# A change to a kernel

A Trainium2 kernel in raw Bass. Each change is traced through the code before it is run; then its result is given, and at the end why.

## The inputs

From the reference program:

~~~python
kernel_name = 'mk_xattn_ffn_d2_seqx_r4_843b65'
~~~

The reference program's inputs, by name, type and shape:

~~~text
x: float32 [2, 512, 256]
ctx_1024: float32 [2, 1024, 256]
fside_Bx16xSxS2_0: float32 [2, 16, 512, 1024]
fside_SxS2_0: float32 [512, 1024]
mask_1x1xSxS2_bk1: bool [1, 1, 512, 1024]
mask_BxS2_bf0: bool [2, 1024]
L0_xattn_Wq: float32 [256, 256]
L0_xattn_bq: float32 [256]
L0_xattn_Wk: float32 [256, 256]
L0_xattn_bk: float32 [256]
L0_xattn_Wv: float32 [256, 256]
L0_xattn_bv: float32 [256]
L0_xattn_Wo: float32 [256, 256]
L0_xattn_bo: float32 [256]
L0_ffn_router_w: float32 [256, 8]
L0_ffn_w0_kernel: float32 [8, 256, 1368]
L0_ffn_w1_kernel: float32 [8, 256, 1368]
L0_ffn_wo_kernel: float32 [8, 1368, 256]
L1_xattn_Wq: float32 [256, 256]
L1_xattn_bq: float32 [256]
L1_xattn_Wk: float32 [256, 256]
L1_xattn_bk: float32 [256]
L1_xattn_Wv: float32 [256, 256]
L1_xattn_bv: float32 [256]
L1_xattn_Wo: float32 [256, 256]
L1_xattn_bo: float32 [256]
L1_ffn_conf_w: float32 [8, 256]
L1_ffn_conf_b: float32 [8]
L1_ffn_gate_w: float32 [8, 1024, 256]
L1_ffn_up_w: float32 [8, 1024, 256]
L1_ffn_down_w: float32 [8, 256, 1024]
L1_ffn_wealth: float32 [8]
~~~

## The kernel

This version passes the check below. Parts that the changes do not touch are left out, as marked.

~~~python
from contextlib import ExitStack, contextmanager
import concourse.bass as bass
from concourse import mybir
F32 = mybir.dt.float32
BF16 = mybir.dt.bfloat16
U8 = mybir.dt.uint8
U32 = mybir.dt.uint32
I32 = mybir.dt.int32
ALU = mybir.AluOpType
ACT = mybir.ActivationFunctionType
AX = mybir.AxisListType
P = 128
B, SQ, SK, D = 2, 512, 1024, 256
# ... lines 14 to 40 left out
class Prog:
# ... lines 42 to 56 left out
    def sb(self, ctx, name, shape, dt):
        return ctx.enter_context(self.nc.sbuf_tensor(name, shape, dt))
# ... lines 59 to 61 left out
        both = self.V[0][:].rearrange("p k h d -> p (k h d)").rearrange("p (i t n) -> p i t n", i=2, t=DT)
# ... lines 63 to 72 left out
    def banks(self, ctx, name, n):
        return ctx.enter_context(self.nc.psum_tensor(name, [P, n, 512], F32))
def identities(pr, pool, zero, done):
    nc = pr.nc
    nc.gpsimd.memset(pr.ident[:], 0.0).then_inc(zero, 1)
# ... lines 78 to 80 left out
    nc.gpsimd.affine_select(out=pr.ident[:], in_=pr.ident[:], compare_op=ALU.not_equal, fill=1.0,
# ... lines 82 to 85 left out
    nc.gpsimd.tensor_copy(pr.ident_bf[:], pr.ident[:]).then_inc(done, 1)
    for p in range(3):
        blk = slice(32 * p, 32 * p + 32)
        pool.wait_ge(done, 3 + p)
        nc.gpsimd.tensor_copy(pr.ident3[blk], pr.ident[blk, blk]).then_inc(done, 1)
    pool.wait_ge(done, 6)
def passed(eng, step):
    eng.sem_inc(step, 1)
class RowPass:
    def __init__(self, pr, c, l, m, tag):
        self.pr, self.l, self.m = pr, l, m
        self.junk = pr.sb(c, f"junk{tag}", [P, 2, 512], F32)
        self.ps = pr.banks(c, f"s_ps{tag}", 2)
        self.ready, self.done = pr.sem(f"s_ready{tag}"), pr.sem(f"mx_done{tag}")
        self.step = pr.sem(f"row_step{tag}")
    def scores(self, pe, jobs):
        for u, j in jobs:
# ... lines 103 to 105 left out
            pe.matmul(self.ps[:, j % 2], stack(self.pr.Q[b], MROW, i % 2, h, slice(qt * P, (qt + 1) * P)),
                      stack(self.pr.K[b], MROW, i % 2, h, slice(half * 512, (half + 1) * 512)),
                      start=True, stop=True).then_inc(self.ready, 1)
    def maxima(self, dve, jobs):
        mx = self.m.mx
        for u, j in jobs:
# ... lines 112 to 119 left out
            self.pr.nc.vector.tensor_tensor_reduce(out=self.junk[:, j % 2], in0=self.ps[:, j % 2],
# ... lines 121 to 124 left out
    after = [(u, j) for u in range(1, NU) for j in range(32)]
# ... lines 126 to 137 left out
class RowRing:
    BANKS = 3
    def __init__(self, pr, c, l, m, first, plan):
        self.pr, self.l, self.m, self.first = pr, l, m, first
        self.junk = pr.sb(c, f"junk{l}", [P, self.BANKS, 512], F32)
        self.ps = pr.banks(c, f"s_ps{l}", self.BANKS)
# ... lines 144 to 147 left out
        if first == 0:
            order += [("job", 0, j) for j in range(26)] + [("turn", 0, 0)]
            order += [("job", 0, j) for j in range(26, 32)] + [("turn", 0, 1)]
        for u in range(NU):
            for kt in range(KT):
                order += [("job", *x) for x in plan[u, kt][:3]]
                if u + 1 < NU and kt in TURN_AT:
                    order.append(("turn", u + 1, TURN_AT.index(kt)))
# ... lines 156 to 167 left out
    def scores(self, pe, jobs):
        for u, j in jobs:
# ... lines 170 to 172 left out
            pe.matmul(self.ps[:, self.bank("job", u, j)],
# ... lines 174 to 176 left out
    def maxima(self, dve, jobs):
        mx = self.m.mx
        for u, j in jobs:
# ... lines 180 to 186 left out
            self.pr.nc.vector.tensor_tensor_reduce(out=self.junk[:, self.bank("job", u, j)],
                                                   in0=self.ps[:, self.bank("job", u, j)],
# ... lines 189 to 200 left out
    def turn(self, pe, u, c2):
        pe.wait_ge(self.cut_done, (u - self.first) * 2 + c2 + 1)
        self.free(pe, "turn", u, c2)
        out = self.ps[:, self.bank("turn", u, c2)].bitcast(BF16)
        for q in range(2 * QT):
            mm = pe.transpose(out[STACK:ROWS, q * P:(q + 1) * P], self.m.mpart[:, c2, q], self.pr.ident_bf[:])
        mm.then_inc(self.turned, 1)
    def write(self, act, u, c2):
# ... lines 209 to 211 left out
        self.pr.nc.scalar.activation(rows.rearrange("p o h q -> p (o h q)"),
                                     self.ps[:, self.bank("turn", u, c2)].bitcast(BF16)[STACK:ROWS],
# ... lines 214 to 229 left out
class FirstMax:
    def __init__(self, pr, c, m):
        self.pr, self.m = pr, m
        self.ps = c.enter_context(pr.nc.psum_tensor("m_ps_first", [P, 1024], BF16))
# ... lines 234 to 241 left out
    def turn(self, pe, c2):
        pe.wait_ge(self.cut_done, c2 + 1)
        if c2:
            pe.wait_ge(self.row_done, 1)
        for q in range(2 * QT):
            mm = pe.transpose(self.ps[STACK:ROWS, q * P:(q + 1) * P], self.m.mpart[:, c2, q], self.pr.ident_bf[:])
        mm.then_inc(self.turned, 1)
    def write(self, act, c2):
        act.wait_ge(self.turned, c2 + 1)
        self.pr.nc.scalar.activation(self.pr.Q[0][STACK:ROWS, 0, 2 * c2:2 * c2 + 2].rearrange("p h q -> p (h q)"),
                                     self.ps[STACK:ROWS, :], ACT.Copy).then_inc(self.row_done, 1)
def opening(pr, m):
    nc, t = pr.nc, pr.t
    with pr.stage() as c:
# ... lines 256 to 273 left out
        row = RowPass(pr, c, 0, m, "_first")
        top = FirstMax(pr, c, m)
        top_f32 = top.ps[:].bitcast(F32)
        turned_w = pr.sb(c, "ahead_turned", [P, 2, 512], F32)
        ahead = RouterAhead(pr, c, 0, m, turned_w, row.ps[:, 0], top_f32[:, 64:72], top_f32)
# ... lines 279 to 285 left out
        s_rstd, s_y, s_tr, s_yT = (pr.sem(f"an0_{x}") for x in ("rstd_done", "y", "tr", "yT"))
        ready, hi_done, rest_done = pr.sem("kq_ready"), pr.sem("kq_hi_done"), pr.sem("kq_rest_done")
# ... lines 288 to 307 left out
        with nc.Block() as block:
            @block.sync
            def _(sp):
# ... lines 311 to 317 left out
                tokens(1)
                sp.wait_ge(const_done, 2)
                for b in range(B):
                    sp.dma_start(pr.K[b][STACK:ROWS].rearrange("p s h k -> p (s h) k"),
                                 const[:].unsqueeze(1).broadcast_to([4, 2 * HG, SK])).then_inc(const_in, 16)
                    sp.dma_start(pr.Q[b][PADROW:PADROW + 1].rearrange("p s h q -> p (s h) q"),
                                 const[1:2, 0:SQ].unsqueeze(1).broadcast_to([1, 2 * HG, SQ])).then_inc(const_in, 16)
                sp.wait_ge(ctx_in[1], 16)
                sp.dma_start(wv[:], t["wvT0"].rearrange("(t p) n -> p t n", p=P)).then_inc(wv_in, 16)
                sp.dma_start(m.bv[:], t["bv0"].partition_broadcast(P)).then_inc(wv_in, 16)
                sp.dma_start(mrow[:], t["mask"].rearrange("(t p) k -> p t k", p=P)).then_inc(m_in, 16)
                sp.dma_start(mcol[:], t["maskT"].rearrange("(t p) k -> p t k", p=P)).then_inc(m_in, 16)
                ahead.load_router(sp)
                def split_done(n):
                    sp.wait_ge(hi_done, n + 1)
                    sp.wait_ge(mid_done, n + 1)
                    sp.wait_ge(lo_done, n + 1)
                def k_out_of(i, b, last):
                    split_done(last)
                    keys_out(pr, sp, 0, [k_parts[:, p] for p in range(3)], k_out[i][b], i, b)
                def q_out_of(i, b, last):
# ... lines 339 to 350 stand in the diff
                k_stack(pr, sp, 0, 0, 1)
                sp.wait_ge(m.q_out[0][1], 48)
                q_stack(pr, sp, 0, 0, 1)
                for b in range(B):
                    k_out_of(1, b, 4)
                    q_out_of(1, b, 5)
                for b in range(B):
                    for i in (2, 3):
                        q_out_of(i, b, 6 + b)
                for b in range(B):
                    for i in (2, 3):
                        k_out_of(i, b, 9 + 2 * b)
                for i in range(NG):
                    for b in range(B):
                        sp.wait_ge(k_out[i][b], 48)
                        sp.wait_ge(m.q_out[i][b], 48)
            @block.gpsimd
            def _(pool):
                g = nc.gpsimd
                identities(pr, pool, id_zero, id_done)
                g.memset(const[:], 1.0).then_inc(const_done, 1)
                pool.wait_ge(const_done, 1)
                g.memset(const[0:1], 0.0).then_inc(const_done, 1)
                pool.wait_ge(wq_in, 48)
                g.tensor_scalar(bq[:], bq[:], 0.25, None, ALU.mult).then_inc(wq_done, 1)
                g.tensor_scalar(by_inner(wq[:]), by_head(wq_raw), 0.25, None, ALU.mult).then_inc(wq_done, 1)
                top.fill(pool)
                for b in range(B):
                    g.memset(pr.V[b][:], 1.0)
                def low(n):
                    if n < NA:
                        pool.wait_ge(rest_done, n + 1)
                    pool.wait_ge(mid_done, n + 1)
# ... lines 384 to 390 stand in the diff
                       allow_small_or_imprecise_dtypes=True)
                g.iota(pr.place[:], pattern=[[1, CAP]], base=0, channel_multiplier=0,
                       allow_small_or_imprecise_dtypes=True)
                for n in range(NA, NC):
                    pool.wait_ge(full_done, n - NA + 1)
                    pool.wait_ge(hi_done, n + 1)
                    pool.wait_ge(lo_done, n - 2)
                    g.tensor_tensor(rest[:, n % 3], full[:, n % 2], part(n, 0), ALU.subtract).then_inc(drest_done, 1)
                    if n > NA:
                        low(n - 1)
                    if n == NA + 2:
                        top.cut(pool, row, 0)
                low(NC - 1)
                pool.wait_ge(v_kept, NV // 2 - OWN)
                g.tensor_tensor(m.vals[:, OWN:NV // 2], m.vals[:, OWN:NV // 2],
                                m.bv[:].unsqueeze(1).broadcast_to([P, NV // 2 - OWN, D]), ALU.add).then_inc(v_sum, 1)
                top.cut(pool, row, 1)
                pool.wait_ge(v_sum, 1)
                ahead.finish(pool, 2)
            @block.tensor
            def _(pe):
                def cell(n, ks=range(DT)):
                    kind, dt, ch = cells[n]
                    w, src = (wk, ctxT) if kind == "k" else (wq, pr.yT)
                    for k in ks:
                        if k == 0:
# ... lines 417 to 424 left out
                            elif n >= NA + 3:
                                pe.wait_ge(full_done, n - 2 - NA)
                                pe.wait_ge(hi_done, n - 2)
# ... lines 428 to 431 left out
                def turn(half):
                    for j in range(2):
                        pe.wait_ge(s_y, 4 * half + 2 * j + 2)
                        if half:
                            pe.wait_ge(s_yT, j + 1)
                        for i in range(2):
                            for k in range(DT):
                                mm = pe.transpose(v_ps[:, j, (k * 2 + i) * P:(k * 2 + i + 1) * P],
                                                  pr.y[:, 4 * half + 2 * j + i, k * P:(k + 1) * P], pr.ident[:])
                        mm.then_inc(s_tr, 1)
# ... lines 442 to 448 left out
                    for k in range(DT):
                        mm = pe.matmul(v_ps[:, n % 2, 0:D], ctxT[:, k, n * P:(n + 1) * P], wv[:, k],
                                       start=(k == 0), stop=(k == DT - 1))
                    mm.then_inc(v_ready, 1)
                pe.wait_ge(id_done, 1)
                for n in range(24):
                    pe.transpose(kq_ps[:, 2, 0:P], pr.ident[:], pr.ident[:])
                cell(0)
                turn(0)
                cell(1)
                cell(2)
                turn(1)
                cell(3)
                cell(4)
                cell(5)
                cell(6)
                cell(7)
                pe.wait_ge(wv_in, 32)
                value(0)
                value(1)
                pe.wait_ge(id_zero, 3)
# ... lines 470 to 475 stand in the diff
                pe.wait_ge(ahead.wn_done, 1)
                pe.wait_ge(pr.load[0][0], 16 * N_DMA)
                for r in range(NC - NA):
                    jobs = jobs_of(r)
                    row.scores(pe, jobs[:2])
                    cell(NA + r, (0,))
                    row.scores(pe, jobs[2:4])
# ... lines 483 to 490 stand in the diff
                    value(2 * OWN + 2 * r)
                    row.scores(pe, jobs[1:])
                    value(2 * OWN + 2 * r + 1)
                    if r == 1:
                        top.turn(pe, 0)
                pe.wait_ge(pr.load[0][1], 16 * N_DMA)
                row.scores(pe, NEXT[:3])
                pe.wait_ge(hi_done, NA + 2)
                pe.wait_ge(full_done, 2)
                ahead.old_part(pe, range(4, 8), kq_ps[:, 0])
                top.turn(pe, 1)
                row.scores(pe, NEXT[3:])
                pe.wait_ge(full_done, 3)
                for n in range(2):
                    pe.matmul(kq_ps[:, 1, 0:D], pr.ident[:], ctxT[:, 0, 0:D], start=True, stop=True)
            @block.scalar
            def _(act):
                a = nc.scalar
                act.dma_start(wk_raw, t["wkT0"].rearrange("(t p) n -> p t n", p=P)).then_inc(wk_in, 16)
                bias_in(act, bk, t["bk0"], wk_in)
                for i in range(4):
# ... lines 512 to 517 stand in the diff
                    a.activation(root[:, h], var[:, h], ACT.Sqrt).then_inc(s_root, 1)
                def turned_out(j):
                    act.wait_ge(s_tr, j + 1)
                    a.activation(pr.yT[:, :, 2 * j * P:2 * (j + 1) * P],
                                 v_ps[:, j % 2].rearrange("p (k n) -> p k n", k=DT), ACT.Copy).then_inc(s_yT, 1)
                def high(n):
                    act.wait_ge(ready, n + 1)
                    if cells[n][0] == "q":
                        act.wait_ge(wq_done, 1)
                    a.activation(part(n, 0), kq_ps[:, n % 3], ACT.Identity, bias=bias(n)).then_inc(hi_done, 1)
                def whole(n):
                    if n >= NA + 2:
                        act.wait_ge(drest_done, n - NA - 1)
                    a.activation(full[:, n % 2], kq_ps[:, n % 3], ACT.Identity, bias=bias(n)).then_inc(full_done, 1)
                def middle(n):
                    if n < NA:
                        act.wait_ge(rest_done, n + 1)
                    else:
                        act.wait_ge(drest_done, n - NA + 1)
                    a.activation(part(n, 1), rest[:, n % 3], ACT.Copy).then_inc(mid_done, 1)
                act.wait_ge(wk_in, 48)
                a.activation(by_inner(wk[:]), by_head(wk_raw), ACT.Copy).then_inc(wk_done, 1)
# ... lines 540 to 561 left out
                ahead.keep_scalar(act)
# ... lines 563 to 568 left out
                for n in range(NA, NC):
# ... lines 570 to 574 left out
                    if n == NA + 2:
                        ahead.store_new(act)
                        ahead.store_old(act, range(0, 4), ahead.out_ps, 1)
# ... lines 578 to 584 left out
                ahead.store_old(act, range(4, 8), kq_ps[:, 0], 2)
                top.write(act, 1)
            @block.vector
            def _(dve):
# ... lines 589 to 616 left out
                def remainder(n):
                    dve.wait_ge(hi_done, n + 1)
# ... lines 619 to 638 left out
                ahead.centre(dve)
# ... lines 640 to 643 left out
                    value_out(n)
                for r in range(8):
                    row.maxima(dve, jobs_of(r))
                row.maxima(dve, NEXT)
class RouterAhead:
    def __init__(self, pr, c, l, m, junk, turn_ps, sum_ps, out_ps):
        self.pr, self.l, self.m = pr, l, m
        self.wo_T, self.bo_T = junk[:, 0], junk[:, 1, 0:DT * P]
        self.turn_ps, self.sum_ps, self.out_ps = turn_ps, sum_ps, out_ps
        self.bo_col = pr.sb(c, f"bo_col{l}", [P, DT], F32)
        self.out = pr.sb(c, f"ahead{l}", [P, 96], F32)
        self.std = pr.sb(c, f"std_old{l}", [P, NT], F32)
        self.rw_in, self.wt_in, self.bc_in = (pr.sem(f"{x}{l}") for x in ("rw_in", "wt_in", "bc_in"))
        self.sum_ready, self.wt_ready = pr.sem(f"rsum_{l}"), pr.sem(f"wt_ready{l}")
        self.old_ready, self.new_ready = pr.sem(f"ahead_old{l}"), pr.sem(f"ahead_new{l}")
        self.wc_done, self.wn_done, self.bn_done = (pr.sem(f"{x}{l}") for x in ("wc_done", "wn_done", "bn_done"))
        self.out_done, self.fin = pr.sem(f"ahead_out{l}"), pr.sem(f"ahead_fin{l}")
    def load_router(self, eng):
        t = self.pr.t
        eng.dma_start(self.pr.rw[:], t[("router", "confT")[self.l]].rearrange("(t p) e -> p t e", p=P)
                      ).then_inc(self.rw_in, 16)
# ... lines 665 to 670 stand in the diff
        pe.wait_ge(self.rw_in, 16)
        for k in range(DT):
            mm = pe.matmul(self.sum_ps, self.pr.ones[:], self.pr.rw[:, k], start=(k == 0), stop=(k == DT - 1))
        mm.then_inc(self.sum_ready, 1)
    def turn(self, pe):
        pe.wait_ge(self.wt_in, 16)
        for k in range(DT):
            for n in range(DT):
                mm = pe.transpose(self.turn_ps[:, (k * DT + n) * P:(k * DT + n + 1) * P],
                                  self.m.wo[:, k, n * P:(n + 1) * P], self.pr.ident[:])
        mm.then_inc(self.wt_ready, 1)
    def old_part(self, pe, tiles, ps):
        pr = self.pr
        pe.wait_ge(self.wc_done, 1)
        for g in tiles:
            for k in range(DT):
                mm = pe.matmul(ps[:, g * 8:(g + 1) * 8], pr.yT[:, k, g * P:(g + 1) * P], pr.wc[:, k],
                               start=(k == 0), stop=(k == DT - 1))
        mm.then_inc(self.old_ready, 1)
    def new_part(self, pe):
        pr = self.pr
        pe.wait_ge(self.wn_done, 1)
        for k in range(DT):
            for n in range(DT):
                pe.matmul(self.out_ps[:, 72 + 8 * k:80 + 8 * k], self.wo_T[:, (k * DT + n) * P:(k * DT + n + 1) * P],
                          pr.wc[:, n], start=(n == 0), stop=(n == DT - 1))
        pe.wait_ge(self.bn_done, DT)
        for n in range(DT):
            mm = pe.matmul(self.out_ps[:, 88:96], self.bo_T[:, n * P:(n + 1) * P], pr.wc[:, n],
                           start=(n == 0), stop=(n == DT - 1))
        mm.then_inc(self.new_ready, 1)
# ... lines 702 to 704 left out
        self.pr.nc.vector.scalar_tensor_tensor(out=self.pr.wc[:], in0=self.sum_ps.unsqueeze(1).broadcast_to([P, DT, 8]),
                                               scalar=-1.0 / D, in1=self.pr.rw[:],
                                               op0=ALU.mult, op1=ALU.add).then_inc(self.wc_done, 1)
    def keep(self, dve):
        dve.wait_ge(self.wt_ready, 1)
        self.pr.nc.vector.tensor_copy(self.wo_T, self.turn_ps).then_inc(self.wn_done, 1)
# ... lines 711 to 713 left out
    def spread(self, pool):
        pool.wait_ge(self.bc_in, 16 * DT)
        for n in range(DT):
            self.pr.nc.gpsimd.tensor_scalar(self.bo_T[:, n * P:(n + 1) * P], self.pr.ones[:], self.bo_col[:, n:n + 1],
                                            None, ALU.mult).then_inc(self.bn_done, 1)
    def store_old(self, act, tiles, ps, n):
        act.wait_ge(self.old_ready, n)
        at = slice(tiles[0] * 8, (tiles[-1] + 1) * 8)
        self.pr.nc.scalar.activation(self.out[:, at], ps[:, at], ACT.Copy).then_inc(self.out_done, 1)
# ... lines 723 to 740 left out
class NormSteps:
    def __init__(self, pr, c, tag):
        self.pr, self.tag = pr, tag
# ... lines 744 to 748 left out
        self.s_mv, self.s_rstd = (pr.sem(f"{tag}_{x}") for x in ("mv", "rstd"))
        self.s_y, self.s_tr, self.s_yT = (pr.sem(f"{tag}_{x}") for x in ("y", "tr", "yT"))
    def vector(self, dve):
        nc, pr = self.pr.nc, self.pr
# ... lines 753 to 758 left out
        nc, pr = self.pr.nc, self.pr
# ... lines 760 to 766 left out
        nc, pr = self.pr.nc, self.pr
# ... lines 768 to 780 left out
        nc, pr = self.pr.nc, self.pr
# ... lines 782 to 789 left out
    def tensor(self, pe, ps, use=None):
        for j in range(NT // 2):
# ... lines 792 to 794 left out
            for i in range(2):
                for k in range(DT):
                    mm = pe.transpose(ps[:, j % 2, (k * 2 + i) * P:(k * 2 + i + 1) * P],
                                      self.pr.y[:, 2 * j + i, k * P:(k + 1) * P], self.pr.ident[:])
# ... lines 799 to 803 left out
    def scalar(self, act, ps, between=None):
# ... lines 805 to 808 left out
        for j in range(NT // 2):
            act.wait_ge(self.s_tr, j + 1)
            self.pr.nc.scalar.activation(self.pr.yT[:, :, 2 * j * P:2 * (j + 1) * P],
                                         ps[:, j % 2].rearrange("p (k n) -> p k n", k=DT),
# ... lines 813 to 817 left out
def bias_in(eng, dst, src, done):
    for i in range(2):
        at = slice(i * HG * DH, (i + 1) * HG * DH)
        eng.dma_start(dst[at], src[at].rearrange("(h d) t -> d h t", h=HG)).then_inc(done, 16)
# ... lines 822 to 835 left out
def keys_out(pr, eng, l, parts, done, i, b):
    dst = scratch(pr, "k_scr", l, i, b, SK)
    at = i % 2 * HG * DH
    for p in range(3):
        eng.dma_start(dst[:, p], parts[p][at:at + HG * DH, i // 2, b * SK:(b + 1) * SK]).then_inc(done, 16)
# ... lines 841 to 845 left out
class Queries:
    CH = TOK // 512
    NQ = DT * CH
    def __init__(self, pr, c, m, prob, tps, qps):
        self.pr, self.m, self.tps, self.qps = pr, m, tps, qps
# ... lines 851 to 853 left out
        flat = prob[:].rearrange("p i h q -> p (i h q)")
        self.wq_raw, self.wq = (flat[:, i * 512:(i + 1) * 512].rearrange("p (t n) -> p t n", t=DT) for i in range(2))
        self.full, self.rest = (flat[:, i * 1024:(i + 1) * 1024].rearrange("p (i n) -> p i n", i=2) for i in (1, 2))
        self.padin = flat[0:B, 3072:3072 + SK // 4].bitcast(U8)
        self.padbf = flat[0:B, 3584:3584 + SK // 2].bitcast(BF16)
        self.w_in, self.p_in, self.wq_done = (pr.sem(x) for x in ("wq_in1", "p_in1", "wq_done1"))
        self.b4, self.ready, self.full_done, self.hi_done = (pr.sem(f"{x}1") for x in ("bq4_", "q_ready", "q_full_", "q_hi"))
        self.rest_done, self.mid_done, self.lo_done, self.s_pad = (
            pr.sem(f"{x}1") for x in ("q_rest_", "q_mid", "q_lo", "s_pad"))
    def part(self, n, p):
        dt, ch = divmod(n, self.CH)
        return self.m.q_parts[:, p, dt, ch * 512:(ch + 1) * 512]
    def send(self, sp, i, b):
        n = i // 2 * self.CH + b
        sp.wait_ge(self.hi_done, n + 1)
        sp.wait_ge(self.mid_done, n + 1)
        sp.wait_ge(self.lo_done, n + 1)
        queries_out(self.pr, sp, 1, self.m, i, b)
    def sync(self, sp, ahead):
        pr, m, t = self.pr, self.m, self.pr.t
        sp.dma_start(self.wq_raw, t["wqT1"].rearrange("(t p) n -> p t n", p=P)).then_inc(self.w_in, 16)
# ... lines 875 to 881 stand in the diff
        sp.dma_start(m.bv[:], t["bv1"].partition_broadcast(P)).then_inc(m.ctx_in, 16)
        sp.wait_ge(self.s_pad, 1)
# ... lines 884 to 889 stand in the diff
            q_stack(pr, sp, 1, 0, b)
        for part in range(3):
            sp.dma_start(m.bias3[32 * part:32 * part + 32], t["mask_scr"][part]
                         .rearrange("(j r) k q -> r j (k q)", r=32)).then_inc(m.bias3_in, 16)
        for i in range(1, NG):
            for b in range(B):
                self.send(sp, i, b)
    def pool(self, pool):
        self.norm.pool(pool)
        pool.wait_ge(self.w_in, 48)
        self.pr.nc.gpsimd.tensor_copy(by_inner(self.wq), by_head(self.wq_raw)).then_inc(self.wq_done, 1)
    def tensor(self, pe, ahead):
        self.norm.tensor(pe, self.tps)
        pe.wait_ge(self.wq_done, 1)
        for n in range(self.NQ):
            dt, ch = divmod(n, self.CH)
            pe.wait_ge(self.norm.s_yT, NT // 4 * (ch + 1))
            for k in range(DT):
                mm = pe.matmul(self.qps[:, n], self.wq[:, k, dt * P:(dt + 1) * P],
                               self.pr.yT[:, k, ch * 512:(ch + 1) * 512], start=(k == 0), stop=(k == DT - 1))
# ... lines 910 to 916 stand in the diff
            act.wait_ge(self.rest_done, n + 1)
            a.activation(self.part(n, 1), self.rest[:, n % 2], ACT.Copy).then_inc(self.mid_done, 1)
        def pad_rows():
            act.wait_ge(self.p_in, 16)
            a.activation(self.padbf, self.padin, ACT.Copy, scale=-BIG).then_inc(self.s_pad, 1)
        self.norm.scalar(act, self.tps, pad_rows)
        act.wait_ge(self.w_in, 48)
        a.activation(self.bq4[:], self.bq[:], ACT.Copy, scale=0.25).then_inc(self.b4, 1)
        act.wait_ge(self.b4, 1)
        for n in range(self.NQ):
            dt = n // self.CH
            act.wait_ge(self.ready, n + 1)
            if n >= 2:
                act.wait_ge(self.rest_done, n - 1)
            a.activation(self.full[:, n % 2], self.qps[:, n], ACT.Identity, bias=self.bq4[:, dt:dt + 1],
                         scale=0.25).then_inc(self.full_done, 1)
            a.activation(self.part(n, 0), self.qps[:, n], ACT.Identity, bias=self.bq4[:, dt:dt + 1],
                         scale=0.25).then_inc(self.hi_done, 1)
            if n >= 1:
                middle(n - 1)
        middle(self.NQ - 1)
    def vector(self, dve, ahead):
        v = self.pr.nc.vector
        def low(n):
            dve.wait_ge(self.mid_done, n + 1)
            v.tensor_tensor(self.part(n, 2), self.rest[:, n % 2], self.part(n, 1), ALU.subtract).then_inc(self.lo_done, 1)
        self.norm.vector(dve)
        for n in range(self.NQ):
            dve.wait_ge(self.full_done, n + 1)
            dve.wait_ge(self.hi_done, n + 1)
            if n >= 2:
                dve.wait_ge(self.lo_done, n - 1)
            v.tensor_tensor(self.rest[:, n % 2], self.full[:, n % 2], self.part(n, 0),
                            ALU.subtract).then_inc(self.rest_done, 1)
            if n >= 1:
# ... lines 952 to 959 stand in the diff
    nc, t = pr.nc, pr.t
    with pr.stage() as c:
        K, Q, V, load = pr.K, pr.Q, pr.V, pr.load[l]
        prob = pr.sb(c, f"prob{l}", [P, 2, HG, SQ], F32)
        mx = m.mx
        plan = row_plan(EARLY if l == 0 else 0)
        row = RowRing(pr, c, l, m, 1 - l, plan)
        st_ps = pr.banks(c, f"st_ps{l}", 4)
        o_ps = pr.banks(c, f"o_ps{l}", 1)
        x_bias = pr.sem(f"x_bias{l}")
        st_ready, exp_done, pv_done = (pr.sem(f"{x}{l}") for x in ("st_ready", "exp_done", "pv_done"))
        pool_step, sp_step = (pr.sem(f"{x}_step{l}") for x in ("pool", "sp"))
        evac_done, v_copied = (pr.sem(f"{x}{l}") for x in ("evac_done", "v_copied"))
        v_ready, v_read, v_sum = (pr.sem(f"{x}{l}") for x in ("v1_ready", "v1_read", "v1_sum"))
        if l == 1:
            ask = Queries(pr, c, m, prob, row.ps, st_ps)
            ahead = RouterAhead(pr, c, 1, m, row.junk, row.ps[:, 2], o_ps[:, 0, 64:72], o_ps[:, 0])
        if l == 0:
            cols = pr.sb(c, "mask1_cols", [P, KT, SQ], F32)
            cparts = pr.sb(c, "mask1_parts", [P, 3, KT, SQ], BF16)
            cols_in, cut_step, cut_done, cut_out = (pr.sem(x) for x in ("cols_in", "cut_step", "cut_done", "cut_out"))
        with nc.Block() as block:
            @block.sync
            def _(sp):
                if l == 1:
                    ask.sync(sp, ahead)
# ... lines 986 to 1012 left out
            def _(pool):
# ... lines 1014 to 1039 left out
                if l == 1:
                    ask.pool(pool)
                    row.fill(pool)
                    ahead.spread(pool)
# ... lines 1044 to 1056 left out
                    pool.wait_ge(ask.norm.s_rstd, 5)
                    ahead.deviation(pool, ask.norm.var, ask.norm.rstd)
                    ahead.finish(pool, 1)
# ... lines 1060 to 1082 left out
            def _(pe):
                pe.sem_inc(pv_done, 2)
                def head_scores(u, kt, h):
# ... lines 1086 to 1090 left out
                    pe.matmul(st_ps[:, h], stack(K[b], ROWS, i % 2, h, slice(kt * P, (kt + 1) * P)),
                              stack(Q[b], ROWS, i % 2, h, slice(0, SQ)), start=True, stop=False)
                def head_bias(kt, h):
                    if l == 0:
                        mm = pe.matmul(st_ps[:, h], pr.ident_bf[:], m.bias_hi[:, kt], start=False, stop=True)
                    else:
                        for j in range(4):
                            mm = pe.matmul(st_ps[32 * j:32 * j + 32, h], pr.ident3[:], m.bias3[:, j, kt],
# ... lines 1099 to 1102 left out
                    pe.wait_ge(exp_done, u * 16 + 2 * kt + 4)
                    if kt == 0:
                        pe.wait_ge(evac_done, u + 2)
                        pe.wait_ge(v_copied, u + 1)
                    for h in range(HG):
                        mm = pe.matmul(o_ps[32 * h:32 * h + 32, 0], V[u % B][:, kt, h], prob[:, kt % 2, h],
                                       start=(kt == 0), stop=(kt == KT - 1))
                    mm.then_inc(pv_done, 1)
                def value(n):
                    if n >= 4:
                        pe.wait_ge(v_read, n - 3)
                    else:
                        pe.wait_ge(ask.hi_done, n + 1)
                    for k in range(DT):
                        mm = pe.matmul(st_ps[:, n % 4, 0:D], m.ctx[:, k, n * P:(n + 1) * P], m.wv[:, k],
                                       start=(k == 0), stop=(k == DT - 1))
                    mm.then_inc(v_ready, 1)
                def stay_warm(n):
                    for _ in range(n):
                        pe.matmul(o_ps[:, 0, 0:D], pr.ident[:], pr.yT[:, 0, 0:D], start=True, stop=True)
                if l == 1:
# ... lines 1124 to 1133 stand in the diff
                    pe.wait_ge(load[1], 16 * N_DMA)
                else:
                    pe.wait_ge(m.pad_in, 16 * B)
                    pe.wait_ge(m.ctx_in, 48)
                    for n in range(B * KT):
                        row.scores(pe, [(0, 2 * n), (0, 2 * n + 1)])
                        value(n)
                        if n == 12:
                            row.turn(pe, 0, 0)
                    pe.wait_ge(ahead.out_done, 3)
                    stay_warm(4)
                    row.turn(pe, 0, 1)
                    pe.wait_ge(load[1], 16 * N_DMA)
                    pe.wait_ge(m.bias3_in, 48)
                    pe.wait_ge(v_read, B * KT)
                def step(u, kt):
                    jobs = plan[u, kt]
                    for v, j in jobs:
                        if j == 0:
                            pe.wait_ge(load[v % B], (v // B + 1) * (16 * N_DMA))
                    if l == 0:
                        head_scores(u, kt, 0)
# ... lines 1156 to 1175 left out
                    if u + 1 < NU and kt in TURN_AT:
                        row.turn(pe, u + 1, TURN_AT.index(kt))
# ... lines 1178 to 1185 left out
            def _(act):
                act.sem_inc(exp_done, 2)
                act.sem_inc(evac_done, 2)
                if l == 1:
                    ask.scalar(act)
                    nc.scalar.activation(m.warm[:], pr.desc[:], ACT.Exp)
                    ahead.store_new(act)
                    ahead.store_old(act, range(NT), ahead.out_ps, 1)
                    for n in range(B * KT):
                        act.wait_ge(v_ready, n + 1)
                        nc.scalar.activation(m.vals[:, n], st_ps[:, n % 4, 0:D], ACT.Copy).then_inc(v_read, 1)
# ... lines 1197 to 1199 left out
                    act.wait_ge(ask.lo_done, ask.NQ)
# ... lines 1201 to 1204 left out
                for u in range(NU):
                    for kt in range(KT):
                        for hp in range(2):
# ... lines 1208 to 1210 left out
                            nc.scalar.activation(prob[:, kt % 2, 2 * hp:2 * hp + 2], st_ps[:, 2 * hp:2 * hp + 2],
# ... lines 1212 to 1218 left out
            def _(dve):
                if l == 0:
                    dve.sem_inc(row.done, 32 + len(plan[-1, 0]))
                else:
                    ask.vector(dve, ahead)
# ... lines 1224 to 1228 left out
def project(pr, c, l, m):
# ... lines 1230 to 1240 left out
    with nc.Block() as block:
        if l == 1:
            @block.sync
            def _(sp):
# ... lines 1245 to 1250 left out
        def _(pe):
            def to_tokens(i):
# ... lines 1253 to 1255 left out
                for g in range(NG):
                    mm = pe.transpose(o_ps[:, i % 3, g * P:(g + 1) * P], m.out[:, g, b, q * P:(q + 1) * P], pr.ident[:])
                mm.then_inc(o_ready, 1)
            def back(i):
# ... lines 1260 to 1262 left out
                for k in range(DT):
                    mm = pe.transpose(t_ps[:, i % 2, k * P:(k + 1) * P], o[:, i % 2, k * P:(k + 1) * P], pr.ident[:])
# ... lines 1265 to 1283 left out
        def _(act):
# ... lines 1285 to 1297 left out
        def _(dve):
# ... lines 1299 to 1358 left out
def moe_capacity(pr):
# ... lines 1360 to 1363 left out
    with pr.stage() as c:
# ... lines 1365 to 1389 left out
        ec = [pr.y, pr.yT[:].rearrange("p t n -> p (t n)").rearrange("p (g m) -> p g m", g=NT)]
# ... lines 1391 to 1408 left out
        with nc.Block() as block:
            @block.sync
            def _(sp):
# ... lines 1412 to 1438 left out
            def _(pool):
# ... lines 1440 to 1460 left out
            def _(pe):
# ... lines 1462 to 1473 left out
                def turn_shares(j):
# ... lines 1475 to 1477 left out
                    for i in range(2):
                        for h in range(2):
                            mm = pe.transpose(tps[:, j % 2, (h * 2 + i) * P:(h * 2 + i + 1) * P],
                                              comb[:, 2 * j + i, 4 * h:4 * h + 4].rearrange("p e c -> p (e c)"),
                                              pr.ident[:])
# ... lines 1483 to 1513 left out
                for g in range(NT):
                    r, at = divmod(g, 4)
                    mm = pe.matmul(rps[CAP * at:CAP * at + CAP, r * P:(r + 1) * P], comb[:, g, E0 - 1], pr.ident[:],
# ... lines 1517 to 1555 left out
            def _(act):
# ... lines 1557 to 1583 left out
            def _(dve):
# ... lines 1585 to 1667 left out
def moe_top2(pr):
    nc, t = pr.nc, pr.t
    with pr.stage() as c:
# ... lines 1671 to 1700 left out
        both = lambda name: pr.sb(c, name, [P, 2, NT, E1], F32)
# ... lines 1702 to 1729 left out
        row_share = pr.sb(c, "row_share", [P, 2, 1], F32)
        gu_ps = pr.banks(c, "gu_ps", 4)
        xt_ps = pr.banks(c, "xt_ps", 1)
        y_ps = pr.banks(c, "y2_ps", 1)
        rps, ips = gu_ps[:, 3], y_ps[:, 0]
        xg_in = [pr.sem(f"xg_in{s}") for s in range(2)]
        y_sent = [pr.sem(f"y_sent{s}") for s in range(2)]
        xt_ready, xT_done = (pr.sem(x) for x in ("xt_ready", "xT_done"))
        g_ready, u_ready, silu_done, prod_done = (pr.sem(x) for x in ("g_ready", "u_ready", "silu_done", "prod_done"))
        y_ready, y_copied = (pr.sem(x) for x in ("y2_ready", "y2_copied"))
        rs_in = [pr.sem(f"rs_in{s}") for s in range(2)]
        OWN = 13
        def all_sent(eng):
            eng.wait_ge(y_sent[0], 16 * (TILES - TILES // 2))
            eng.wait_ge(y_sent[1], 16 * (TILES // 2))
        with nc.Block() as block:
            @block.sync
            def _(sp):
                sp.dma_start(cb[:], t["conf_b"].partition_broadcast(P)).then_inc(c_in, 16)
                sp.dma_start(wealth[:], t["wealth"].partition_broadcast(P)).then_inc(c_in, 16)
                load_gate(sp, 0, 0)
# ... lines 1751 to 1756 stand in the diff
                for T in range(1, TILES):
# ... lines 1758 to 1766 stand in the diff
                all_sent(sp)
            @block.gpsimd
            def _(pool):
                g = nc.gpsimd
                loose = dict(allow_small_or_imprecise_dtypes=True)
                g.iota(part_line[:], pattern=[[P, TOK // P]], base=0, channel_multiplier=0,
                       **loose).then_inc(iota_done, 1)
                g.iota(line[:], pattern=[[1, P]], base=0, channel_multiplier=0, **loose).then_inc(iota_done, 1)
                g.iota(high[:], pattern=[[1, NT]], base=0, channel_multiplier=0, **loose).then_inc(iota_done, 1)
                g.iota(low_t[:], pattern=[[0, NT]], base=0, channel_multiplier=1, **loose).then_inc(iota_done, 1)
                g.iota(dump[:], pattern=[[0, 1]], base=TOK, channel_multiplier=1, **loose).then_inc(iota_done, 1)
                g.iota(below[:], pattern=[[1, E1], [-1, E1]], base=0, channel_multiplier=0,
                       **loose).then_inc(fill_done, 1)
                g.memset(chosen[:, NT], 0.0).then_inc(fill_done, 1)
                g.tensor_copy(lower_bf[:], pr.lower[:]).then_inc(fill_done, 1)
                g.tensor_copy(ones_bf[:], pr.ones[:]).then_inc(fill_done, 1)
                pool.wait_ge(fill_done, 1)
                g.tensor_scalar(sooner[:], below[:], 0.0, None, ALU.is_gt).then_inc(fill_done, 1)
                pool.wait_ge(spot_done, 1)
                pool.wait_ge(iota_done, 5)
                for n in range(OWN - NT, NT):
# ... lines 1788 to 1791 left out
                def fetch(T):
                    if T >= 2:
                        pool.wait_ge(xt_ready, T - 1)
                    pool.indirect_dma_start(out=xg[:, T % 2], out_offset=None, in_=t["y_scr"],
                                            in_offset=bass.IndirectOffsetOnAxis(ap=rows[:, T:T + 1], axis=0),
                                            bounds_check=TOK - 1).then_inc(xg_in[T % 2], 16)
# ... lines 1798 to 1815 left out
                                            oob_is_err=False, compute_op=ALU.add).then_inc(y_sent[T % 2], 16)
                fetch(0)
                fetch(1)
                fetch_share(0)
                fetch_share(1)
                for T in range(TILES):
                    if T + 2 < TILES:
                        fetch(T + 2)
                    deliver(T)
                    if T + 2 < TILES:
                        fetch_share(T + 2)
            @block.tensor
            def _(pe):
                def stay_warm(n):
                    for _ in range(n):
                        pe.transpose(xt_ps[:, 0, 0:P], pr.ident[:], pr.ident[:])
                stay_warm(44)
                pe.wait_ge(fill_done, 4)
                pe.wait_ge(c_done, 1)
                flat = chosen[:].rearrange("p g e -> p (g e)")
                pe.matmul(rps[:, 0:(NT + 1) * E1], lower_bf[:], flat, start=True, stop=False)
                for far in range(1, NT + 1):
# ... lines 1838 to 1843 stand in the diff
                        pe.wait_ge(own_row, 1)
                    elif n >= OWN:
                        pe.wait_ge(row_done, n - OWN + 1)
                    mm = pe.matmul(ips[:, 0:3 * TILES], hot_row[:, n],
# ... lines 1848 to 1854 stand in the diff
                        mm = pe.transpose(xt_ps[:, 0, k * P:(k + 1) * P], xg[:, T % 2, k * P:(k + 1) * P], pr.ident[:])
                    mm.then_inc(xt_ready, 1)
                def up(T, w, bank, h, done):
                    for j in range(4):
                        for k in range(DT):
                            mm = pe.matmul(gu_ps[:, bank, j * P:(j + 1) * P],
                                           w[:, T % NS, k, (4 * h + j) * P:(4 * h + j + 1) * P],
                                           xgT[:, T % 2, k], start=(k == 0), stop=(k == DT - 1))
                    mm.then_inc(done, 1)
                def down(T, h):
                    pe.wait_ge(prod_done, 2 * T + h + 1)
                    if h == 0 and T:
                        pe.wait_ge(y_copied, T)
                    for j in range(4):
                        mm = pe.matmul(y_ps[:, 0, 0:D], prod[:, h, j * P:(j + 1) * P],
                                       wd[:, T % NS, 4 * h + j],
                                       start=(h == 0 and j == 0), stop=(h == 1 and j == 3))
                    if h == 1:
                        mm.then_inc(y_ready, 1)
                def begin(T):
                    pe.wait_ge(w_in[T % NS], T // NS * 48 + 48)
                    pe.wait_ge(xT_done, T + 1)
# ... lines 1877 to 1894 left out
            def _(act):
# ... lines 1896 to 1918 left out
            def _(dve):
# ... lines 1920 to 2023 left out
def main_program(nc, t):
    with ExitStack() as ctx:
        pr = Prog(nc, t)
        pr.x = pr.sb(ctx, "x_tok", [P, NT, D], F32)
        pr.y = pr.sb(ctx, "y_tok", [P, NT, D], F32)
        pr.stats = pr.sb(ctx, "x_stats", [P, NT, 6], F32)
        pr.yT = pr.sb(ctx, "y_T", [P, DT, TOK], F32)
        pr.ident = pr.sb(ctx, "ident", [P, P], F32)
        pr.ident_bf = pr.sb(ctx, "ident_bf", [P, P], BF16)
        pr.ident3 = pr.sb(ctx, "ident3", [3 * 32, 32], BF16)
        pr.rw = pr.sb(ctx, "router", [P, DT, 8], F32)
        pr.wc = pr.sb(ctx, "router_centred", [P, DT, 8], F32)
        pr.xw = pr.sb(ctx, "logits_old", [P, NT, 8], F32)
        pr.lw = pr.sb(ctx, "logits_add", [P, NT, 8], F32)
        pr.late_bk = pr.sb(ctx, "late_bk", [P, DT], F32)
        pr.x_saved = pr.sem("x_saved")
        pr.late_in, pr.late_out = pr.sem("late_in"), pr.sem("late_out")
        pr.load = [[pr.sem(f"kq_in{l}{b}") for b in range(B)] for l in range(2)]
        pr.lower = pr.sb(ctx, "lower", [P, P], F32)
        pr.ones = pr.sb(ctx, "ones", [P, P], F32)
        pr.desc = pr.sb(ctx, "desc", [P, 8], F32)
        pr.place = pr.sb(ctx, "place", [P, CAP], F32)
# ... lines 2046 to 2056 left out
    T = lambda x: np.ascontiguousarray(np.swapaxes(x, -1, -2))
# ... lines 2058 to 2102 left out
~~~

## The check

Each version is built for the chip and then run in the instruction-level simulator with its race detector on. The run must end, and the outputs must be finite and agree with the reference within bounds. A version can fail by a data race, a semaphore race, a deadlock, NaN or inf, wrong values, a read of memory that it has not written, or a refusal by the build. The simulator fills memory that was never written with NaN and refuses most reads of bytes that still belong to an earlier tile. The race detector takes semaphore waits and drains, with what follows from them, as order. Queue order serves between TensorE's matmuls and transposes, except in the row-tile case below; on another engine it does not order a compute instruction's write after an earlier compute instruction's read, whatever the distance. It also counts as data races, when nothing orders them, two engines on one PSUM bank and 32-partition quadrant, reads included; two matmuls from different row tiles of one tiling mode into one bank and quadrant; and two Pool instructions in which different Q7 cores both read or both write the same 16 partitions, the cores being counted from each operand's start partition. A wait on an engine's compute instruction covers its earlier compute instructions. Most reads of SBUF or PSUM bytes last written under another tensor's name are refused, padding included.

## Change 1, to the kernel above

~~~diff
--- before.py
+++ after.py
@@ -339,12 +339,12 @@
                     split_done(last)
                     queries_out(pr, sp, 0, m, i, b)
                 k_out_of(0, 0, 1)
+                ahead.load_output(sp)
                 q_out_of(0, 0, 2)
                 sp.wait_ge(k_out[0][0], 48)
                 k_stack(pr, sp, 0, 0, 0)
                 sp.wait_ge(m.q_out[0][0], 48)
                 q_stack(pr, sp, 0, 0, 0)
-                ahead.load_output(sp)
                 k_out_of(0, 1, 4)
                 q_out_of(0, 1, 5)
                 sp.wait_ge(k_out[0][1], 48)
@@ -384,7 +384,8 @@
                     g.tensor_tensor(part(n, 2), rest[:, n % 3], part(n, 1), ALU.subtract).then_inc(lo_done, 1)
                 for n in range(NA):
                     low(n)
-                ahead.spread(pool)
+                    if n == 2:
+                        ahead.spread(pool)
                 pool.wait_ge(s_rstd, 10)
                 ahead.deviation(pool, var, rstd)
                 g.iota(pr.desc[:], pattern=[[-1, 8]], base=8, channel_multiplier=0,
@@ -470,6 +471,7 @@
                 ahead.total(pe)
                 ahead.turn(pe)
                 ahead.old_part(pe, range(0, 4), ahead.out_ps)
+                ahead.new_part(pe)
                 value(2)
                 value(3)
                 pe.wait_ge(const_in, 16 * 2 * B)
@@ -483,8 +485,6 @@
                     cell(NA + r, (1,))
                     row.scores(pe, jobs[4:])
                     value(OWN + r)
-                    if r == 1:
-                        ahead.new_part(pe)
                 for r in range(4):
                     jobs = jobs_of(4 + r)
                     row.scores(pe, jobs[:1])
@@ -512,6 +512,7 @@
                     cols = slice(i * 512, (i + 1) * 512)
                     act.dma_start(ctxT[:, :, cols],
                                   t["ctxT"][:, cols].rearrange("(t p) n -> p t n", p=P)).then_inc(ctx_in[i], 16)
+                ahead.load_bias(act)
                 def deviation(half):
                     act.wait_ge(s_var, half + 1)
                     h = slice(half * NT // 2, (half + 1) * NT // 2)
@@ -665,6 +666,8 @@
     def load_output(self, eng):
         t = self.pr.t
         eng.dma_start(self.m.wo[:, :, 0:D], t[f"woT{self.l}"].rearrange("(t p) n -> p t n", p=P)).then_inc(self.wt_in, 16)
+    def load_bias(self, eng):
+        t = self.pr.t
         for k in range(DT):
             eng.dma_start(self.bo_col[:, k:k + 1], t[f"bo{self.l}"][k * P:(k + 1) * P].unsqueeze(1)).then_inc(self.bc_in, 16)
     def total(self, pe):
@@ -875,7 +878,6 @@
         bias_in(sp, self.bq, t["bq1"], self.w_in)
         sp.dma_start(self.padin.bitcast(U32), t["pad"]).then_inc(self.p_in, 16)
         ahead.load_router(sp)
-        ahead.load_output(sp)
         sp.dma_start(m.bias_rows[:], t["amask"].rearrange("(t p) k -> p t k", p=P)).then_inc(m.rows_in, 16)
         sp.dma_start(m.ctx, t["ctxT"].rearrange("(t p) n -> p t n", p=P)).then_inc(m.ctx_in, 16)
         sp.dma_start(m.wv[:], t["wvT1"].rearrange("(t p) n -> p t n", p=P)).then_inc(m.ctx_in, 16)
@@ -884,6 +886,8 @@
         for b in range(B):
             sp.dma_start(pr.K[b][PADROW:PADROW + 1].rearrange("p s h k -> p (s h) k"),
                          self.padbf[b:b + 1].unsqueeze(1).broadcast_to([1, 2 * HG, SK])).then_inc(m.pad_in, 16)
+        ahead.load_output(sp)
+        ahead.load_bias(sp)
         for b in range(B):
             self.send(sp, 0, b)
             sp.wait_ge(m.q_out[0][b], 48)
@@ -910,7 +914,6 @@
             mm.then_inc(self.ready, 1)
             if n == 1:
                 ahead.total(pe)
-                ahead.turn(pe)
     def scalar(self, act):
         a = self.pr.nc.scalar
         def middle(n):
@@ -952,8 +955,8 @@
                 low(n - 1)
             if n == 1:
                 ahead.centre(dve)
-                ahead.keep(dve)
         low(self.NQ - 1)
+        ahead.keep(dve)
 class Mem:
     pass
 def attend(pr, l, m):
@@ -1124,10 +1127,13 @@
                     stay_warm(8)
                     ask.tensor(pe, ahead)
                     ahead.old_part(pe, range(NT), ahead.out_ps)
-                    ahead.new_part(pe)
+                    ahead.turn(pe)
                     pe.wait_ge(ask.norm.s_yT, NT // 2)
-                    for _ in range(3):
-                        pe.matmul(row.ps[:, 2, 0:D], pr.ident[:], pr.yT[:, 0, 0:D], start=True, stop=True)
+                    pe.wait_ge(ask.hi_done, ask.NQ)
+                    for n in range(5):
+                        if n == 2:
+                            ahead.new_part(pe)
+                        pe.matmul(st_ps[:, 3, 0:D], pr.ident[:], pr.yT[:, 0, 0:D], start=True, stop=True)
                 pe.wait_ge(load[0], 16 * N_DMA)
                 if l == 0:
                     pe.sem_inc(row.ready, 32 + len(plan[-1, 0]))
@@ -1751,6 +1757,8 @@
                 load_up(sp, 0, 0)
                 sp.wait_ge(y_out, 16)
                 load_down(sp, 0, 0)
+                for s in range(2):
+                    sp.wait_ge(xg_in[s], 16)
                 sp.wait_ge(share_done, 1)
                 sp.dma_start(shares.rearrange("(t p k) -> p t k", p=P, k=2), share[:]).then_inc(share_out, 16)
                 sp.wait_ge(table_done, 1)
@@ -1758,9 +1766,6 @@
                     e = sp.value_load(table[0:1, T:T + 1], min_val=0, max_val=E1 - 1)
                     if T >= NS:
                         sp.wait_ge(y_ready, T - NS + 1)
-                    if T == 1:
-                        for s in range(2):
-                            sp.wait_ge(xg_in[s], 16)
                     load_gate(sp, e, T % NS)
                     load_up(sp, e, T % NS)
                     load_down(sp, e, T % NS)
@@ -1838,6 +1843,7 @@
                     mm = pe.matmul(rps[:, far * E1:(NT + 1) * E1], ones_bf[:], flat[:, 0:(NT + 1 - far) * E1],
                                    start=False, stop=(far == NT))
                 mm.then_inc(r_ready, 1)
+                stay_warm(22)
                 pe.wait_ge(tok_done, 4)
                 for n in range(2 * NT):
                     if n == 0:
@@ -1848,7 +1854,7 @@
                                    hot_token[:, n].rearrange("p o t -> p (o t)"),
                                    start=(n == 0), stop=(n == 2 * NT - 1))
                 mm.then_inc(i_ready, 1)
-                stay_warm(20)
+                stay_warm(40)
                 def turn_x(T):
                     pe.wait_ge(xg_in[T % 2], T // 2 * 16 + 16)
                     for k in range(DT):
~~~

### Trace

1. Hunks in order.
   - Opening, SP: `ahead.load_output(sp)` moves up. It writes `m.wo` and raises `wt_in`.
   - Opening, Pool: `ahead.spread(pool)` runs inside the `low` loop at n == 2 (`bo_T`, `bn_done`).
   - Opening, PE: `new_part` moves from r == 1 to just after `old_part` (`out_ps` columns 72:96, `new_ready`).
   - Opening, ACT: a new `load_bias(act)` fills `bo_col` and raises `bc_in`.
   - `load_output` is split into `load_output` and `load_bias`.
   - `Queries.sync`: both loads move behind `s_pad` and the pad DMAs.
   - `Queries.tensor`/`vector`: `turn` leaves n == 1, and `keep` goes behind the last `low`.
   - `attend`, l = 1: `turn` follows `old_part`. Five warming matmuls go to `st_ps[:, 3]`, and `new_part` sits between the second and third.
   - `moe_top2`: SP's `xg_in` waits move ahead of `share_done`. PE gets `stay_warm(22)`, and 20 becomes 40.

2. Split loader. `t = self.pr.t` is defined in both methods, so both resolve. `bc_in` still gains 16 per k, which is 32 for DT = 2, and `spread` waits `16 * DT` = 32. Opening calls `load_output(sp)` and `load_bias(act)`; layer 1 calls both on SP. Each happens once per object, so neither sum is short.

3. Opening, Pool. Does `spread` at n == 2 wait on something that needs a later `low`? It waits only for `bc_in` 32, which ACT's queue raises from DRAM with no prior engine wait printed in front. SP's `k_out_of(0, 0, 1)`, ahead of `load_output`, needs `lo_done` 2, given by `low(0)` and `low(1)` before the spread. The next, `q_out_of(0, 0, 2)`, needs `lo_done` 3, given by `low(2)`, also before it. No circle arises there. `spread` writes `turned_w[:, 1]`, whose only other visible user is `new_part`; that reads it after `pe.wait_ge(self.bn_done, DT)`, and the second increment also covers the first. `pr.ones` is filled in lines left out, but its PE reader `total` is behind `id_zero` 3, and on Pool the identities code is ahead in both versions.

4. Opening, PE. `new_part` now waits `wn_done` before `value(2)` and `value(3)`; formerly `pe.wait_ge(ahead.wn_done, 1)` came after them. Could the producer need those values? The producer is `ahead.keep_scalar(act)`. The values work out as OWN = 4: `value(OWN + r)` for r 0..3 follows values 0..3, then 8..15 follow, so NV = 16. Pool adds the bias to `OWN:NV // 2`, behind `v_kept` 4; values 0..3 appear to belong to DVE's `value_out`, after `centre`. PE already needed `centre` for `old_part`, so DVE reaches it without values 2 and 3. ACT lines 540 to 561 are left out; the names visible (`high`, `middle`, `turned_out`) serve cells 0..7 and the turns, all issued before `new_part`. The printed lines give no circle.

5. Same place, bank of `top.ps`. `total` writes columns 64:72, `old_part` 0:32, `new_part` 72:96. The Trainium skill's PSUM page says `first_mm` clears bits over the whole bank and leaves the data. Each group here ends before the next begins, so completed sums keep their data. Does another engine touch the bank meanwhile? DVE's `centre` read is closed by `pe.wait_ge(self.wc_done, 1)` in `old_part`. ACT reads it in `store_new`, which by its place precedes `store_old(act, range(0, 4), ahead.out_ps, 1)`. Its body is left out, but `new_ready` is its evident wait and now fires earlier on PE, with no later write until `top.turn`. The turn's gate, `cut_done`, and ACT's order are unaltered.

6. `row.ps[:, 0]` holds `turn_ps`. The first `row.scores` into it still stands behind `wn_done` 1, both in `new_part` and in the retained wait.

7. Layer 1 loads. SP reaches them after `s_pad`, which ACT raises in `pad_rows` after `p_in`; `p_in` is an earlier SP DMA. Pool blocks in `spread` for `bc_in` 32 after `ask.pool` has finished the norm, so ACT's `pad_rows` has nothing visible to wait for beyond it. PE's `turn` waits `wt_in` 16 before it reads `m.wo`.

8. Layer 1 chain. PE: four query groups, `old_part` (`wc_done` from DVE at n == 1, after `total` at n == 1), then `turn`. DVE: n = 0..3, `low(3)` behind `mid_done` 4, then `keep` behind `wt_ready`. ACT: `middle(3)` needs `rest_done` 4, which DVE raises before `low(3)`. PE waits `hi_done` 4, then warms twice, and `new_part` waits `wn_done` 1. Each link points to earlier work, so the chain ends.

9. Is `st_ps[:, 3]` free for warming? It is `qps[:, 3]`, read by ACT twice for n = 3: `full`, then `part(3, 0)` with `hi_done`. `pe.wait_ge(ask.hi_done, ask.NQ)` covers both. `value(3)` writes it later from PE itself, 256 columns against 256, with `start=True`. `pr.yT` is complete behind `s_yT` NT // 2 and is an fp32 operand as before.

10. Removed warming on `row.ps[:, 2]`. DVE's `keep` reads that bank; PE's later `row.scores` into it follows `new_part`'s `wn_done` wait. `row.junk[:, 0]`, read by `new_part`, is overwritten by `maxima` only after score matmuls that PE issues later; their completion covers the earlier reads.

11. `moe_top2`, SP. Does fetch 0 or 1 need `share_out` or the table? `fetch(T)` for T < 2 has no wait of its own; it reads `rows` and `y_scr`, and stands ahead of `fetch_share(0)` on Pool. So `xg_in` 16 does not hang on the share DMA; some lines before it are left out. Could `fetch(2)` meet SP's wait instead? It waits `xt_ready` 1, which PE raises after `xg_in[0]` ≥ 16, so 16 is reached by fetch 0 alone; `fetch(3)` likewise waits `xt_ready` 2. The weight loads for T ≥ 1 remain behind the same waits.

12. `stay_warm(22)` writes only `xt_ps`, a bank of its own; `rps` is `gu_ps[:, 3]` and `ips` is `y_ps[:, 0]`. No reader of `xt_ps` exists before `turn_x(0)` raises `xt_ready`, after the 40.

13. Weighing. No printed line breaks an order, a bank or a sum. The riskiest new access is the warming write to `st_ps[:, 3]`, closed by `pe.wait_ge(ask.hi_done, ask.NQ)`. The chief residual doubt is a hang through unseen ACT lines before `keep_scalar`. The forecast is that the version should pass.

Verdict before the run: it passes the check (chance of passing: 84 in 100).

### Result

The version passed the check. It also gave the right result on a Trainium2 chip.

## Why change 1 passed

A near version failed with a data race:

~~~text
PsumBankConflict: PSUM bank conflict (core 0): DVE READ(s_ps1) and the earlier PE WRITE(s_ps1) both use PSUM bank 2, partitions 0-31, and nothing orders them: the earlier instruction is PE instruction #2009 and engine DVE is only synchronized with PE instructions through #2007.
Prior Instruction I-5588 :  PE Matmult out=[dt.float32@s_ps1_set+1024:[[1536, 128], [1, 256]]] in=[dt.float32@y_T_set:[[2048, 128], [1, 256]], dt.float32@ident_set:[[128, 128], [1, 128]]] start_tensor_calc=True stop_tensor_calc=True tile_size=(128, 128) tile_position=(0, 0) 
[cut]
~~~

From that version to this one:

~~~diff
--- before.py
+++ after.py
@@ -1130,8 +1130,9 @@
                     ahead.turn(pe)
                     pe.wait_ge(ask.norm.s_yT, NT // 2)
+                    pe.wait_ge(ask.hi_done, ask.NQ)
                     for n in range(5):
                         if n == 2:
                             ahead.new_part(pe)
-                        pe.matmul(row.ps[:, 2, 0:D], pr.ident[:], pr.yT[:, 0, 0:D], start=True, stop=True)
+                        pe.matmul(st_ps[:, 3, 0:D], pr.ident[:], pr.yT[:, 0, 0:D], start=True, stop=True)
                 pe.wait_ge(load[0], 16 * N_DMA)
                 if l == 0:
~~~

The layer-1 block could most easily have broken where PE now issues `ahead.turn(pe)`, two warming matmuls, then `new_part`. `turn` leaves its transposes in `row.ps[:, 2]`. `keep` copies that bank on DVE after only `wait_ge(self.wt_ready, 1)`, and PE waits for the copy (`wn_done`) only inside `new_part`. The first two warming matmuls therefore run with nothing ordering them against the DVE read.

The near version aimed them at `row.ps[:, 2, 0:D]`. Its message shows that write: `s_ps1` offset 1024 is bank 1024 / 512 = 2, 256 columns wide, from `y_T` and `ident`. DVE is synchronized through PE #2007 but not #2009. Likely #2007 is the last transpose; #2009 is one of the two warming matmuls ahead of `new_part`. Before the change all three warming matmuls followed `new_part`, so `wn_done` protected them.

Here they write `st_ps[:, 3, 0:D]` instead. The last prior user is ACT, which reads `qps[:, 3]` twice; `pe.wait_ge(ask.hi_done, ask.NQ)`, with NQ = 2 × 2 = 4, covers both. The deciding rule is the PSUM page's: two engines may not touch one bank and quadrant together, so a semaphore must separate them. Chip result of the near version: not run.

The trace in hindsight. The forecast was right. Step 9 decided it: it names the new bank, its two ACT reads and `ask.hi_done`; step 10 adds that `keep` reads `row.ps[:, 2]`, without spelling out that two warming matmuls there would have preceded `wn_done`. Recounted: `bc_in` 32, NQ 4 and values 8..15 hold.

Steps 3, 4, 5, 7 and 11 leaned on left-out lines: the fill of `pr.ones`, ACT around `keep_scalar`, `store_new`, the body of the norm, and the Pool work before the fetches. The pass settles the doubted hang in this check, and the chip run gave the right result.

To carry over. When filler matmuls move ahead of the wait that protected their PSUM bank, check which engine still reads the bank they write, and that PE waits for that engine's last read first.
